# A change to a kernel

A Trainium2 kernel in raw Bass. Each change is traced through the code before it is run; then its result is given, and at the end why.

## The inputs

From the reference program:

~~~python
kernel_name = 'mk_lm_tower_d1_tok_ids4096_r4_ae824a'
~~~

The reference program's inputs, by name, type and shape:

~~~text
x: int32 [4, 1024]
mask_BS_i1_0: int32 [4, 1024]
mask_BS_i0_1: int32 [4, 1024]
L0_tok_weight: float32 [8000, 1024]
L0_tok_lora_A_cl: float32 [8000, 128]
L0_tok_lora_B_cl: float32 [128, 1024]
L0_tok_lora_A_lm: float32 [8000, 128]
L0_tok_lora_B_lm: float32 [128, 1024]
L0_tok_lora_A_cl_prime: float32 [8000, 128]
L0_tok_lora_B_cl_prime: float32 [128, 1024]
L0_attn_Wq: float32 [1024, 1024]
L0_attn_Wk: float32 [256, 1024]
L0_attn_Wv: float32 [256, 1024]
L0_attn_Wo: float32 [1024, 1024]
L0_ffn_up: float32 [16, 64, 256]
L0_ffn_down: float32 [16, 256, 64]
L0_ffn_perm: int32 [1024]
~~~

## The kernel

This version passes the check below. Parts that the changes do not touch are left out, as marked.

~~~python
import concourse.bass as bass
from concourse import mybir
from contextlib import ExitStack
F32 = mybir.dt.float32
F32R = mybir.dt.float32r
I32 = mybir.dt.int32
ALU = mybir.AluOpType
ACT = mybir.ActivationFunctionType
AX_X = mybir.AxisListType.X
P = 128
B, S, D = 4, 1024, 1024
V, R = 8000, 128
NH, NKV = 32, 8
HD = D // NH
GQ = NH // NKV
T = S // P
KT = D // P
H = S // 2
FH, FD, FM = 16, 64, 256
MT = 2 + NKV
SCALE = float(HD) ** -0.5
EPS = 1e-5
NEG = -2.0 ** 126
C_B, C_V, C_M, C_O, C_U, NCHUNK = 0, 4, 6, 16, 24, 28
STEPS = [(qh, kt) for qh in range(2) for kt in range(4 * (qh + 1))]
NSTEP = len(STEPS)
DIAG = [n for n, (qh, kt) in enumerate(STEPS) if kt >= 4 * qh]
PIECES = []
for _qt in range(T):
# ... lines 30 to 33 left out
    if _qt == 3:
        FIRST = len(PIECES)
NPIECE = len(PIECES)
USES = PIECES[:FIRST + 3] + [("T", 0)] + PIECES[FIRST + 3:] + [("T", 1)]
NUSE = len(USES)
MROWS = 4 * GQ
def before(k):
    return sum(u[0] == "P" for u in USES[:k])
WEIGHTED = [[-2, -1], [], [0], [1], [2, 3], [], [4], [5], [6], [7], [8], [9]]
def plan(first):
    width = [step_range(n)[1] for n in range(NSTEP)]
    begin = 3 if first else 0
    work = [[2 * width[n]] * 2 + [4 * width[m] for m in WEIGHTED[n] for _ in range(2)] +
            [0 if WEIGHTED[n] else IDLE] for n in range(NSTEP)]
    cost = [110 + (u[3] * u[5] if u[0] == "P" else 500) for u in USES]
    total, k, done, spent = sum(sum(x) for x in work[begin:]), 0, 0, 0
    result = []
    for n in range(NSTEP):
        row = []
        for x in work[n]:
            here = []
            while n >= begin and k < NUSE and done * total <= spent * sum(cost):
                here.append(k)
                done += cost[k]
                k += 1
            row.append(here)
            if n >= begin:
                spent += x
        result.append(row)
    result[-1][-1] += range(k, NUSE)
    return result
IDLE = 1500
F_PAIRS = [6, 0]
V_BANKS = [0, 1, 4, 5]
V_TURNS = {0: T - 2, 3: T - 1}
def step_range(n):
    qh, kt = STEPS[n]
    q0 = max(H * qh, P * kt)
    return q0, H * (qh + 1) - q0
PLAN = {first: plan(first) for first in (False, True)}
START = [[], []] + [list(range(NUSE * n // 10, NUSE * (n + 1) // 10)) for n in range(10)]
def program(nc, ids, mask1, mask0, table_w, table_a1, table_a23, chunks, down, cos, sin, perm_up, perm_down, out):
    with ExitStack() as ctx:
        def sb(name, shape, dt=F32):
            return ctx.enter_context(nc.sbuf_tensor(name, shape, dt))
        def sem(name):
            return ctx.enter_context(nc.semaphore(name))
        qk_dram = nc.dram_tensor("qk_dram", (2, MT * P, S), F32, kind="Internal").ap()
        y_dram = nc.dram_tensor("y_dram", (2 * D, S), F32, kind="Internal").ap()
        z_dram = nc.dram_tensor("z_dram", (D, S), F32, kind="Internal").ap()
        m_dram = nc.dram_tensor("m_dram", (2, 2, 2, MROWS, P), F32, kind="Internal").ap()
# ... lines 85 to 89 left out
        work = sb("work", [P, 3, GQ, H])
# ... lines 91 to 121 left out
        ps = ctx.enter_context(nc.psum_tensor("ps", [P, 8, 512], F32))
# ... lines 123 to 137 left out
        def hi(s):
            return ring[:, 2 * s, :]
        def lo(s):
            return ring[:, 2 * s + 1, :]
        def slot(c):
            if c < C_V:
                return b_w[:, c, 0, :], b_w[:, c, 1, :], 768
            if c == C_V + 1:
                return kst[:, 0, :], kst[:, 1, :], 1024
            s = {C_V: 3, C_M: 2, C_M + 1: 3}[c]
            return hi(s), lo(s), 1024
        def f32(ap):
            return ap.bitcast(F32)
# ... lines 151 to 158 left out
        w_lo = sem("w_lo")
# ... lines 160 to 204 left out
        op_ps = sem("op_ps")
        op_set = sem("op_set")
# ... lines 207 to 210 left out
        gel_set = sem("gel_set")
# ... lines 212 to 216 left out
        f_set = sem("f_set")
# ... lines 218 to 225 left out
        def _(sp):
            def gate(s, value):
                sp.wait_ge(s, value)
                sp.sem_inc(gate_sp, 1)
# ... lines 230 to 233 left out
            def load_chunk(b, c, u):
                gate(w_lo, b * NCHUNK + c + 1)
                sp.dma_start(raw[:, u, :], chunks[bass.ds(c, 1), :, :].rearrange("o p n -> (o p) n")).then_inc(raw_in[u], 16)
            def load_group(b, g, u, x):
                cols = slice(H * x, H * x + H)
                for row, half in ((0, 0), (1, 1), (2, 0)):
                    sp.dma_start(f32(ring[HD * row:HD * row + HD, 4 * u:4 * u + GQ, cols]),
                                 qk_dram[half, bass.ds((2 + g) * P, P), cols].rearrange("(j d) n -> d j n", d=HD)).then_inc(qk_in[u][x], 16)
                for row, half in ((0, 0), (1, 0), (2, 1)):
                    sp.dma_start(f32(kst[HD * row:HD * row + HD, u, cols]),
                                 qk_dram[half, bass.ds(g * HD, HD), cols]).then_inc(qk_in[u][x], 16)
            def max_rows(gi, u, x):
                gate(mx_rd, gi * NUSE + USES.index(("T", x)) + 3)
                sp.dma_start(m_dram[0, u, x, :, :], f32(m_hi[:, x, :])).then_inc(m_st, 16)
                sp.dma_start(m_dram[1, u, x, :, :], f32(m_lo[:, x, :])).then_inc(m_st, 16)
                gate(m_st, (gi * 2 + x + 1) * 32)
                for half in range(2):
                    sp.dma_start(f32(ring[96 + half:97 + half, 4 * u:4 * u + GQ, H * x:H * x + H]),
                                 m_dram[half, u, x, :, :].rearrange("(o j t) n -> o j (t n)", o=1, j=GQ)).then_inc(m_in[x], 16)
# ... lines 253 to 257 left out
            with sp.Fori(0, B) as b:
                for c in range(C_M, 10):
                    load_chunk(b, c, c % 2)
                def store(m):
                    for hf in range(2):
                        gate(p_lo, (b * MT + m) * 2 + hf + 3)
                        for x, src in ((0, r_hi), (1, r_lo)):
                            sp.dma_start(qk_dram[x, bass.ds(m * P, P), H * hf:H * hf + H], f32(src[:, hf, :])).then_inc(p_out[hf], 16)
                with sp.Fori(0, 2) as mm:
                    for u in range(2):
# ... lines 268 to 285 left out
                def group(g, u, ahead=True):
                    gi = b * NKV + g
                    max_rows(gi + 1, 1 - u, 0)
                    if ahead:
                        gate(st_ps, gi * NSTEP + 8)
                        load_group(b, g + 2, u, 0)
                        gate(st_ps, gi * NSTEP + NSTEP)
                        load_group(b, g + 2, u, 1)
                    max_rows(gi + 1, 1 - u, 1)
                with sp.Fori(0, 3) as gg:
                    for u in range(2):
                        group(gg * 2 + u, u)
                group(6, 0, ahead=False)
                for c in range(18, 20):
                    load_chunk(b, c, c % 2)
                gate(o_ps, (b + 1) * (2 * NKV))
                sp.dma_start(down_sb, down).then_inc(down_in, 16)
                with sp.Fori(0, 4) as n:
                    for u in range(2):
                        load_chunk(b, n * 2 + u + 20, u)
                with sp.Fori(0, T) as t:
                    gate(y_lo, (b * 2 + 1) * T + t + 3)
                    for x, src in enumerate((x_hi, x_lo)):
                        sp.dma_start(y_dram[D * x:D * x + D, bass.ds(t * P, P)].rearrange("(k p) n -> p k n", p=P),
                                     f32(src[:, :, bass.ds(t * P, P)])).then_inc(y_out, 16)
                for c in range(C_M):
                    load_chunk(b + 1, c, c % 2)
                gate(y_out, (b + 1) * (32 * T))
                for u in range(2):
                    gate(z_out[u], (b + 1) * (16 * FH // 4))
                for x in range(4):
                    cols = slice(2 * P * x, 2 * P * x + 2 * P)
                    sp.dma_start(z_sb[:, :, cols], z_dram[:, cols].rearrange("(k p) n -> p k n", p=P)).then_inc(z_in[x], 16)
                for t in range(T):
                    gate(f_set, b * T + t + 3)
                    sp.dma_start(out[bass.ds((b * T + t) * P, P), :], h[:, t, :]).then_inc(stored[t // 2], 16)
            for x in range(4):
                sp.wait_ge(stored[x], 32 * (B + 1))
        @block.gpsimd
        def _(pool):
# ... lines 326 to 342 left out
            def gate(s, value):
                pool.wait_ge(s, value)
                pool.sem_inc(gate_pool, 1)
            def split_lo(b, c, s, u):
                gate(w_hi, b * NCHUNK + c + 1)
                pool.tensor_tensor(lo(s), raw[:, u, :], f32(hi(s)), ALU.subtract).then_inc(w_lo, 1)
            def first_lo(b, c):
                dst_hi, dst_lo, n = slot(c)
                gate(w_hi, b * NCHUNK + c + 1)
                pool.tensor_tensor(dst_lo, raw[:, c % 2, 0:n], f32(dst_hi), ALU.subtract).then_inc(w_lo, 1)
            def lora_rows(t):
                u = t % 4
                for dst, table, k in ((a_rows[u][:, 0:R], table_a1, 0), (a_rows[u][:, R:3 * R], table_a23, 1)):
                    pool.indirect_dma_start(dst, None, table, bass.IndirectOffsetOnAxis(ap=a_now[:, t // 4, k, u:u + 1], axis=0)).then_inc(a_in[u], 16)
# ... lines 357 to 362 left out
            with pool.Fori(0, B) as b:
# ... lines 364 to 381 left out
                def rotated_lo(m, hf):
                    gate(p_hi, (b * MT + m) * 2 + hf + 1)
                    pool.tensor_tensor(r_lo[:, hf, :], r_cos[:, hf, :], f32(r_hi[:, hf, :]), ALU.subtract).then_inc(p_lo, 1)
# ... lines 385 to 392 left out
                def values(g, u):
                    pool.tensor_copy(vg[:, u, :, :], v_all[:, :, bass.ds(g * HD, HD)]).then_inc(vg_set, 1)
                def group(g, u, first=False, last=False):
                    gi = b * NKV + g
                    for n in range(NSTEP):
                        if n in DIAG:
                            gate(e_set, gi * NSTEP + n + 2)
                            pool.affine_select(out=work[:, n % 3, :, 0:P], in_=work[:, n % 3, :, 0:P], compare_op=ALU.is_ge,
                                               fill=0.0, base=0, pattern=[[0, GQ], [1, P]], channel_multiplier=-1).then_inc(e_mask, 1)
                        if n == 4 and not first:
                            split_attn(g - 1, 1)
                        if n == 5 and not last:
                            if not first:
                                gate(o_ps, gi * 2)
                            values(g + 1, 1 - u)
                        if n == 7:
                            split_attn(g, 0)
                        if last and n in (5, 6):
                            c = C_O + n - 5
                            split_lo(b, c, n - 5, c % 2)
                def split_attn(g, qh):
                    k = (b * NKV + g) * 2 + qh
                    gate(o_hi, k + 1)
                    col = x_lo[:, bass.ds(g, 1), H * qh:H * qh + H].rearrange("p o n -> p (o n)")
                    src = x_hi[:, bass.ds(g, 1), H * qh:H * qh + H].rearrange("p o n -> p (o n)")
                    pool.tensor_tensor(col, attn[:, qh, :], f32(src), ALU.subtract).then_inc(o_lo, 1)
                gate(v_set, (b + 1) * T + 4)
                values(0, 0)
                group(0, 0, first=True)
                with pool.Fori(0, 3) as gg:
                    group(gg * 2 + 1, 1)
                    group(gg * 2 + 2, 0)
                group(7, 1, last=True)
                split_attn(7, 1)
                for c in range(18, 20):
                    split_lo(b, c, c - 16, c % 2)
                with pool.Fori(0, 2) as nn:
                    for k in range(4):
                        split_lo(b, nn * 4 + 20 + k, k, k % 2)
                gate(y_out, (b + 1) * (32 * T))
                pool.wait_ge(pu_set, 1)
                pool.tensor_copy(a_now[:, 0, :, :], idx_all[:, 1:3, bass.ds((b + 1) * T, T // 2)]).then_inc(idx_cp, 1)
                gate(idx_cp, b * 3 + 4)
                def gather(hh):
                    pool.indirect_dma_start(f32(x_lo[:, hh % 4, :]), None, y_dram, bass.IndirectOffsetOnAxis(ap=pu[:, hh:hh + 1], axis=0)).then_inc(t_in[hh % 4], 16)
                for hh in range(4):
                    gather(hh)
                for pp in range(FH // 2):
                    for hh in (2 * pp, 2 * pp + 1):
                        if hh + 4 < FH:
                            gate(up_ps, (b * (FH // 2) + pp) * 4 + 3 + hh % 2)
                            gather(hh + 4)
                    if 2 <= pp < 6:
                        lora_rows(pp - 2)
# ... lines 447 to 449 left out
                    pool.indirect_dma_start(z_dram, bass.IndirectOffsetOnAxis(ap=pd[:, pp:pp + 1], axis=0),
                                            d_out[:, pp % 2, :], None).then_inc(z_out[pp % 2], 16)
                for c in range(C_V, C_M):
                    first_lo(b + 1, c)
# ... lines 454 to 456 left out
        def _(act):
# ... lines 458 to 460 left out
            def gate(s, value):
                act.wait_ge(s, value)
                act.sem_inc(gate_act, 1)
            def split_hi(b, pair, s, u):
                gate(raw_in[u], (b * (NCHUNK // 2) + pair + 1) * 16)
                act.activation(hi(s), raw[:, u, :], ACT.Copy).then_inc(w_hi, 1)
            def first_hi(b, c):
                dst_hi, _, n = slot(c)
                gate(raw_in[c % 2], (b * (NCHUNK // 2) + c // 2 + 1) * 16)
                act.activation(dst_hi, raw[:, c % 2, 0:n], ACT.Copy).then_inc(w_hi, 1)
            def root(ln, t):
                gate(ln_ve, ln * T + t + 1)
                act.activation(sd[:, t:t + 1], ve[:, t:t + 1], ACT.Sqrt).then_inc(ln_sd, 1)
            def stream_hi(ln, t, pair):
                gate(y_ps, ln * T + t + 1)
                act.activation(x_hi[:, :, P * t:P * t + P], ps[:, pair:pair + 2, :].rearrange("p a (k n) -> p (a k) n", n=P), ACT.Copy).then_inc(y_hi, 1)
            def lora_hi(b, t):
                gate(at_ps, b * T + t + 1)
                act.activation(a_t[t % 2][:, 0, :], ps[:, t % 2, 0:3 * R], ACT.Copy).then_inc(at_hi, 1)
# ... lines 480 to 485 left out
            with act.Fori(0, B) as b:
# ... lines 487 to 502 left out
                def rotated_hi(m, hf):
                    gate(p_add, (b * MT + m) * 2 + hf + 1)
                    act.wait_ge(p_out[hf], (b * MT + m + 1) * 32)
                    act.activation(r_hi[:, hf, :], r_cos[:, hf, :], ACT.Copy).then_inc(p_hi, 1)
# ... lines 507 to 515 left out
                def group(g, first=False, last=False):
                    gi = b * NKV + g
                    for n in range(NSTEP):
                        w = step_range(n)[1]
                        if first and n == 2:
                            gate(p_lo, (b + 1) * (2 * MT) + 2)
                        act.wait_ge(st_ps, gi * NSTEP + n + 1)
                        act.activation(work[:, n % 3, :, 0:w], ps[:, 0:GQ, 0:w], ACT.Exp, scale=SCALE).then_inc(e_set, 1)
                        if n == 2 and not first:
                            attn_hi(g - 1, 1)
                        if n == 6:
                            attn_hi(g, 0)
                        if last and n in (4, 5):
                            split_hi(b, C_O // 2, n - 4, n - 4)
                def attn_hi(g, qh):
                    gate(o_nm, (b * NKV + g) * 2 + qh + 2)
                    act.activation(x_hi[:, bass.ds(g, 1), H * qh:H * qh + H].rearrange("p o n -> p (o n)"),
                                   attn[:, qh, :], ACT.Copy).then_inc(o_hi, 1)
# ... lines 534 to 537 left out
                group(7, last=True)
                attn_hi(7, 1)
                gate(st_ps, (b + 1) * (NKV * NSTEP))
                for c in range(18, 20):
                    split_hi(b, c // 2, c - 16, c % 2)
                def next_hi(c):
                    gate(op_ps, (b * 4 + (c - 20) // 2 + 1) * T)
                    split_hi(b, c // 2, c % 4, c % 2)
                for c in range(20, 26):
                    next_hi(c)
                ln = b * 2 + 1
                for t in range(T + 2):
                    if t < T:
                        root(ln, t)
                    else:
                        next_hi(26 + t - T)
                    if t >= 2:
                        stream_hi(ln, t - 2, 4 + 2 * (t % 2))
                for pp in range(FH // 2):
                    for c, done in {3: ((0, 2),), 5: ((1, 4),), 6: ((2, 6),), 7: ((3, 6),)}.get(pp, ()):
                        gate(up_ps, (b * (FH // 2) + done) * 4)
                        first_hi(b + 1, c)
                    for hf in range(2):
                        for e in range(2):
                            n = (b * (FH // 2) + pp) * 4 + 2 * hf + e
                            act.wait_ge(up_ps, n + 1)
                            if pp and e == 0:
                                act.wait_ge(dn_ps, (b * (FH // 2) + pp - 1) * 2 + hf + 1)
                            act.activation(gel[:, 2 * hf + e, :, :], ps[:, 2 * e:2 * e + 2, :], ACT.Gelu).then_inc(gel_set, 1)
                gate(up_ps, (b + 1) * (2 * FH))
                first_hi(b + 1, C_V)
                first_hi(b + 1, C_V + 1)
                for t in range(2):
                    lora_hi(b + 1, t)
        @block.vector
        def _(dve):
            v = nc.vector
            dve.sem_inc(h_set, 2)
            dve.sem_inc(y_lo, 2)
            dve.sem_inc(p_out[0], 32)
# ... lines 578 to 583 left out
            def gate(s, value):
                dve.wait_ge(s, value)
                dve.sem_inc(gate_dve, 1)
            chain = [0]
            def link(ins):
                chain[0] += 1
                ins.then_inc(prep, 1)
                dve.wait_ge(prep, chain[0])
            dve.wait_ge(loaded, 3 * 16)
            link(v.memset(mx[:], NEG))
            link(v.tensor_tensor(idx_raw[:, 1, :], idx_raw[:, 1, :], idx_raw[:, 0, :], ALU.mult))
# ... lines 595 to 598 left out
            v.tensor_scalar(idx_all[:, :, 0:B * T], idx_raw[:], 0, V - 1, ALU.max, ALU.min).then_inc(idx_ok, 1)
            dve.wait_ge(tables_in, 4 * 16)
            v.tensor_scalar(pu[FD:P, :], pu[FD:P, :], D, None, ALU.add).then_inc(pu_set, 1)
            def tile_stats(ln, t, k):
                v.bn_stats(out=stats[:, t, k, :], in_=h[:, t, H * k:H * k + H]).then_inc(st_set, 1)
            def tile_mean(ln, t):
                gate(st_set, (ln * T + t) * 2 + 2)
                v.bn_aggr(out=mv[:, t, :], in_=stats[:, t, :, :].rearrange("p k s -> p (k s)")).then_inc(mv_set, 1)
            def tile_var(ln, t):
                gate(mv_set, ln * T + t + 1)
                v.tensor_scalar(ve[:, t:t + 1], mv[:, t, 1:2], EPS, None, ALU.add).then_inc(ln_ve, 1)
            def newton(ln, t, step):
                n = ln * T + t
# ... lines 612 to 623 left out
            def normalise(ln, t):
                gate(ln_nw, (ln * T + t) * 4 + 4)
                v.tensor_scalar(y[:, t % 2, :], h[:, t, :], mv[:, t, 0:1], rstd[:, t:t + 1], ALU.subtract, ALU.mult).then_inc(y_set, 1)
            def layernorm_step(ln, t, extra=None):
                small = [lambda k=k: newton(ln, t - 1, k) for k in range(4)] if t >= 1 else [lambda: None] * 4
                big = []
                if t < T:
                    big = [lambda: tile_stats(ln, t, 0), lambda: tile_stats(ln, t, 1)]
                if extra:
                    big.append(extra)
                for k in range(4):
                    small[k]()
                    if big:
                        big.pop(0)()
                if t < T:
                    tile_mean(ln, t)
                if t >= 1:
                    normalise(ln, t - 1)
                if t < T:
                    tile_var(ln, t)
            def stream_lo(ln, t, pair):
                gate(y_hi, ln * T + t + 1)
                cols = slice(P * t, P * t + P)
                v.tensor_tensor(x_lo[:, :, cols], ps[:, pair:pair + 2, :].rearrange("p a (k n) -> p (a k) n", n=P),
                                f32(x_hi[:, :, cols]), ALU.subtract).then_inc(y_lo, 1)
            def lora_lo(b, t):
                gate(at_hi, b * T + t + 1)
                v.tensor_tensor(a_t[t % 2][:, 1, :], ps[:, t % 2, 0:3 * R], f32(a_t[t % 2][:, 0, :]), ALU.subtract).then_inc(at_lo, 1)
            for t in range(2):
                lora_lo(0, t)
            with dve.Fori(0, B) as b:
                for t in range(T + 1):
                    n = b * T + t
                    if t >= 3:
                        stream_lo(b * 2, t - 3, 6)
                    if t < T:
                        gate(w_in[t % 4], (b * 2 + t // 4 + 1) * 16)
                        gate(emb_ps, n + 1)
                        two = 2 + 2 * (t % 2)
                        v.scalar_tensor_tensor(h[:, t, :], ps[:, two:two + 2, :].rearrange("p a n -> p (a n)"), 2.0, h[:, t, :],
                                               ALU.mult, ALU.add).then_inc(h_set, 1)
                        gate(h_set, n + 3)
                    layernorm_step(b * 2, t, (lambda: lora_lo(b, t + 2)) if t + 2 < T else None)
                for t in (T - 2, T - 1):
                    stream_lo(b * 2, t, 6)
                def rotate(m, u, hf, between=()):
                    fill = list(between)
                    def one():
                        if fill:
                            maximum(0, 0, fill.pop(0))
                    r = (b * MT + m) * 2 + hf
                    gate(p_lo, r + 1)
                    gate(p_ps, r + 1)
                    bank = ps[:, 2 * u + hf, :]
                    v.tensor_tensor(r_sin[:, hf, :], bank, sin_sb[:, H * hf:H * hf + H], ALU.mult).then_inc(p_sin, 1)
                    v.tensor_tensor(r_cos[:, hf, :], bank, cos_sb[:, H * hf:H * hf + H], ALU.mult).then_inc(p_cos, 1)
                    one()
                    gate(p_sin, r + 1)
                    v.stream_shuffle(r_swap, r_sin[:, hf, :], [i ^ 1 for i in range(32)]).then_inc(p_swap, 1)
                    one()
                    gate(p_cos, r + 1)
                    gate(p_swap, r + 1)
                    v.tensor_tensor(r_cos[:, hf, :], r_cos[:, hf, :], r_swap, ALU.add).then_inc(p_add, 1)
                    while fill:
                        one()
                def maximum(g, u, k):
# ... lines 690 to 702 left out
                    else:
                        x = USES[k][1]
                        gate(m_ps, gi * 2 + x + 1)
                        v.tensor_copy(m_hi[:, x, :], bank[0:MROWS, 0:P]).then_inc(m_h, 1)
                        gate(m_h, gi * 2 + x + 1)
                        v.tensor_tensor(m_lo[:, x, :], bank[0:MROWS, 0:P], f32(m_hi[:, x, :]), ALU.subtract).then_inc(mx_rd, 1)
                def normalise_attn(g, qh, between=()):
                    fill = list(between)
                    def one():
                        if fill:
                            maximum(*fill.pop(0))
                    k = (b * NKV + g) * 2 + qh
                    gate(o_ps, k + 1)
                    gate(o_lo, k + 1)
                    v.transpose(rden[:].rearrange("p c i -> p (c i)"), ps[:, 5, :]).then_inc(o_rd, 1)
                    one()
                    gate(o_rd, k * 3 + 1)
                    v.reciprocal(rcol[:], rden[:, :, 0:1]).then_inc(o_rd, 1)
                    one()
                    gate(o_rd, k * 3 + 2)
                    v.transpose(rden[:], rcol[:].to_broadcast([P, H // HD, HD])).then_inc(o_rd, 1)
                    one()
                    gate(o_rd, k * 3 + 3)
                    v.tensor_tensor(attn[:, qh, :], ps[:, 4, :], rden[:].rearrange("p c i -> p (c i)"), ALU.mult).then_inc(o_nm, 1)
                    while fill:
                        one()
# ... lines 729 to 734 left out
                def group(g, u, first=False, last=False):
                    for n in range(NSTEP):
                        todo = [] if last else [(g + 1, 1 - u, k) for here in PLAN[first][n] for k in here]
                        if n == 1 and not first:
                            normalise_attn(g - 1, 1, todo)
                        elif n == 5:
                            normalise_attn(g, 0, todo)
                        else:
                            for use in todo:
                                maximum(*use)
                group(0, 0, first=True)
                with dve.Fori(0, 3) as gg:
                    group(gg * 2 + 1, 1)
                    group(gg * 2 + 2, 0)
                group(7, 1, last=True)
                normalise_attn(7, 1)
                def add_output(n, t, bank):
                    cols = h[:, t, bass.ds(n * 256, 256)]
                    gate(op_ps, (b * 4 + n) * T + t + 1)
                    v.tensor_tensor(cols, ps[:, bank, 0:256], cols, ALU.add).then_inc(op_set, 1)
                with dve.Fori(0, 3) as n:
                    for t in range(T):
                        add_output(n, t, t)
                for t in range(T + 1):
                    if t >= 3:
                        stream_lo(b * 2 + 1, t - 3, 4 + 2 * ((t - 3) % 2))
                    if t < T:
                        add_output(3, t, t % 4)
                        gate(op_set, (b * 4 + 3) * T + t + 1 + 8)
                    layernorm_step(b * 2 + 1, t)
                for t in (T - 2, T - 1):
                    stream_lo(b * 2 + 1, t, 4 + 2 * (t % 2))
                for pp in range(FH // 2):
                    u = pp % 2
                    if pp >= 2:
                        gate(z_out[u], (b * (FH // 4) + pp // 2) * 16)
                    for hf in range(2):
                        gate(dn_ps, (b * (FH // 2) + pp) * 2 + hf + 1)
                        v.tensor_copy(d_out[:, u, H * hf:H * hf + H], ps[:, 4 + 2 * u + hf, :]).then_inc(dn_set, 1)
                for t in range(2):
                    lora_lo(b + 1, t)
                with dve.Fori(0, T // 2) as tt:
                    for u in range(2):
                        row = h[:, bass.ds(tt * 2 + u, 1), :].rearrange("p o n -> p (o n)")
                        gate(f_ps, b * T + tt * 2 + u + 1)
                        v.tensor_tensor(row, ps[:, F_PAIRS[u]:F_PAIRS[u] + 2, :].rearrange("p a n -> p (a n)"), row, ALU.add).then_inc(f_set, 1)
        @block.tensor
        def _(pe):
            mm_ = nc.tensor.matmul
            def gate(s, value):
                pe.wait_ge(s, value)
                pe.sem_inc(gate_pe, 1)
            pe.wait_ge(consts, 7)
            def halves(lhs_hi, lhs_lo, rhs_hi, rhs_lo):
                return ((lhs_hi, rhs_hi), (lhs_lo, rhs_hi), (lhs_hi, rhs_lo))
            def turn_stream(ln, t, pair, ahead):
                n = ln * T + t
                pe.wait_ge(y_set, n + 1)
                pe.wait_ge(y_lo, n + 3 - ahead)
                for k in range(KT):
                    last = nc.tensor.transpose(ps[:, pair + k // 4, P * (k % 4):P * (k % 4) + P], y[:, t % 2, P * k:P * k + P], ident[:])
                last.then_inc(y_ps, 1)
            def turn_rows(b, t):
                pe.wait_ge(a_in[t % 4], (b * 2 + t // 4 + 1) * 32)
                for k in range(3):
                    last = nc.tensor.transpose(ps[:, t % 2, R * k:R * k + R], a_rows[t % 4][:, R * k:R * k + R], ident[:])
                last.then_inc(at_ps, 1)
            def embed(b, t):
                u = t % 2
                n = b * T + t
                pe.wait_ge(at_lo, n + 1)
                pe.wait_ge(h_set, n + 1)
                for c in range(4):
                    dst = ps[:, 2 + 2 * u + c // 2, 256 * (c % 2):256 * (c % 2) + 256]
                    terms = [(l, r) for k in range(3) for l, r in halves(
                        a_t[u][:, 0, R * k:R * k + R], a_t[u][:, 1, R * k:R * k + R],
                        b_w[:, c, 0, 256 * k:256 * k + 256], b_w[:, c, 1, 256 * k:256 * k + 256])]
                    for k, (l, r) in enumerate(terms):
                        last = mm_(dst, l, r, start=k == 0, stop=k == len(terms) - 1)
                last.then_inc(emb_ps, 1)
            def first_tiles(b):
                turn_rows(b, 0)
                turn_rows(b, 1)
                pe.wait_ge(w_lo, b * NCHUNK + C_V + 2)
                embed(b, 0)
                embed(b, 1)
            first_tiles(0)
            with pe.Fori(0, B) as b:
                pe.wait_ge(f_set, b * T + 2)
                turn_rows(b, 2)
                for t in range(2, T):
                    if t < T - 1:
                        turn_rows(b, t + 1)
                    embed(b, t)
                    turn_stream(b * 2, t - 2, 6, 1)
                pe.wait_ge(w_lo, b * NCHUNK + C_M + 2)
                for t in range(T):
                    if t == 2:
                        pe.wait_ge(h_set, (b + 1) * T + 2)
                    pe.wait_ge(y_lo, b * 2 * T + t + 3)
                    pe.wait_ge(v_set, b * T + t + 1)
# ... lines 836 to 845 left out
                def projection(m, u, hf, uses=()):
                    r = (b * MT + m) * 2 + hf
                    pe.wait_ge(p_lo, r + 1)
                    terms = [(l, rr) for k in range(KT) for l, rr in halves(
                        hi(2 + u)[:, P * k:P * k + P], lo(2 + u)[:, P * k:P * k + P],
                        x_hi[:, k, H * hf:H * hf + H], x_lo[:, k, H * hf:H * hf + H])]
                    for k, (l, rr) in enumerate(terms):
                        last = mm_(ps[:, 2 * u + hf, :], l, rr, start=k == 0, stop=k == len(terms) - 1)
                        if k % 6 == 2 and k // 6 < len(uses):
                            maximum(0, 0, uses[k // 6], 0)
                    last.then_inc(p_ps, 1)
                def maximum(g, u, k, half):
                    gi = b * NKV + g
                    bank = ps[:, 6 + k % 2, :]
                    if USES[k][0] == "P":
# ... lines 861 to 864 left out
                        if n == FIRST:
                            pe.wait_ge(qk_in[u][1], (b * (NKV // 2) + half + 1) * 96)
                        pe.wait_ge(mx_rd, gi * NUSE + k + 1)
                        for j in range(heads):
                            last = mm_(bank[:, w * j:w * j + w], ring[0:96, 4 * u + j0 + j, P * qt:P * qt + P], kst[0:96, u, H * kh:H * kh + w],
# ... lines 870 to 907 left out
                def weighted(g, u, n, sums):
                    gi = b * NKV + g
                    qh, kt = STEPS[n]
                    q0, w = step_range(n)
                    c0 = q0 - H * qh
                    if not sums:
                        if n == 0:
                            pe.wait_ge(vg_set, gi + 1)
                        if kt == 0:
                            pe.wait_ge(o_nm, gi * 2 + qh + 1)
                        pe.wait_ge(e_set, gi * NSTEP + n + 2)
                        if n in DIAG:
                            pe.wait_ge(e_mask, gi * len(DIAG) + DIAG.index(n) + 1)
                    bank, lhs = (5, ones[:]) if sums else (4, vg[:, u, kt, :])
                    for j in range(GQ):
                        last = mm_(ps[HD * j:HD * j + HD, bank, c0:c0 + w], lhs, work[:, n % 3, j, 0:w],
                                   start=kt == 0, stop=kt == 4 * qh + 3, skip_group_check=True)
                    if sums and kt == 4 * qh + 3:
                        last.then_inc(o_ps, 1)
                def group(g, u, own, half, first=False, last=False):
                    for n in range(NSTEP):
                        todo = list(PLAN[first][n])
                        def maxima():
                            for k in todo.pop(0):
                                if not last:
                                    maximum(g + 1, 1 - u, k, half)
                        for pair in range(2):
                            maxima()
                            scores(g, u, n, own, pair)
                        for m in WEIGHTED[n]:
                            for sums in (False, True):
                                maxima()
                                if m >= 0:
                                    weighted(g, u, m, sums)
                                elif not first:
                                    weighted(g - 1, 1 - u, NSTEP + m, sums)
                        maxima()
# ... lines 945 to 948 left out
                group(7, 1, 3, 4, last=True)
                for n in (NSTEP - 2, NSTEP - 1):
                    weighted(7, 1, n, False)
                    weighted(7, 1, n, True)
                gate(o_lo, (b + 1) * (2 * NKV) + 1)
                def output(n, nu, t, bank, read):
                    pe.wait_ge(op_set, (b * 4 + n) * T + read)
                    terms = [(l, r) for k in range(KT) for l, r in halves(
                        x_hi[:, k, P * t:P * t + P], x_lo[:, k, P * t:P * t + P],
                        hi(2 * nu + k // 4)[:, 256 * (k % 4):256 * (k % 4) + 256],
                        lo(2 * nu + k // 4)[:, 256 * (k % 4):256 * (k % 4) + 256])]
                    for k, (l, r) in enumerate(terms):
                        last = mm_(ps[:, bank, 0:256], l, r, start=k == 0, stop=k == len(terms) - 1)
                    last.then_inc(op_ps, 1)
                for n in range(3):
                    pe.wait_ge(w_lo, b * NCHUNK + C_O + n * 2 + 2 + 2)
                    for t in range(T):
                        if n == 0 and t == 4:
                            pe.wait_ge(o_lo, (b + 1) * (2 * NKV) + 2)
                        output(n, n % 2, t, t, t + 1)
                pe.wait_ge(w_lo, b * NCHUNK + C_O + 6 + 2 + 2)
                for t in range(T):
                    output(3, 1, t, t % 4, t + 1 if t < 4 else t + 5)
                    if t >= 2:
                        turn_stream(b * 2 + 1, t - 2, 4 + 2 * (t % 2), 2)
                for t in (T - 2, T - 1):
                    turn_stream(b * 2 + 1, t, 4 + 2 * (t % 2), 2)
                pe.wait_ge(y_lo, (b * 2 + 2) * T + 2)
                pe.wait_ge(down_in, (b + 1) * 16)
                pe.wait_ge(w_lo, b * NCHUNK + NCHUNK + 2)
                def up(pp, hf):
                    for e in range(2):
                        hh = 2 * pp + e
                        if hf == 0:
                            pe.wait_ge(t_in[hh % 4], (b * (FH // 4) + hh // 4 + 1) * 16)
                        pe.wait_ge(gel_set, (b * (FH // 2) + pp) * 4 + 2 * hf + e + 1)
                        for m in range(2):
                            w0 = FM * (hh % 4) + P * m
                            for k, w in enumerate((hi(hh // 4), lo(hh // 4))):
                                last = mm_(ps[:, 2 * e + m, :], w[:, w0:w0 + P], x_lo[:, hh % 4, H * hf:H * hf + H], start=k == 0, stop=k == 1)
                        last.then_inc(up_ps, 1)
                def downward(pp, hf):
                    n = (b * (FH // 2) + pp) * 2 + hf
                    pe.wait_ge(dn_set, n + 1)
                    pe.wait_ge(gel_set, (b * (FH // 2) + pp) * 4 + 2 * hf + 4)
                    for m in range(2):
                        for e in range(2):
                            w0 = ((2 * pp + e) * 2 + m) * FD
                            last = mm_(ps[FD * e:FD * e + FD, 4 + 2 * (pp % 2) + hf, :], down_sb[:, w0:w0 + FD],
                                       gel[:, 2 * hf + e, m, :], start=m == 0, stop=m == 1, skip_group_check=True)
                    last.then_inc(dn_ps, 1)
                for pp in range(FH // 2):
                    up(pp, 0)
                    if pp:
                        downward(pp - 1, 1)
                    up(pp, 1)
                    downward(pp, 0)
                downward(FH // 2 - 1, 1)
                pe.wait_ge(gel_set, (b + 1) * (2 * FH) + 2)
                pe.wait_ge(dn_set, (b + 1) * FH + 2)
                first_tiles(b + 1)
                pe.wait_ge(at_lo, (b + 1) * T + 2)
                pe.wait_ge(dn_set, (b + 1) * FH + 4)
                for t in range(T):
                    if t % 2 == 0:
                        pe.wait_ge(z_in[t // 2], (b + 1) * 16)
                    pe.wait_ge(f_set, b * T + t + 1)
                    for k in range(KT):
                        last = nc.tensor.transpose(ps[:, F_PAIRS[t % 2] + k // 4, P * (k % 4):P * (k % 4) + P], z_sb[:, k, P * t:P * t + P], ident[:])
                    last.then_inc(f_ps, 1)
def _tiles(w, rows):
    k, n = w.shape[0] // P, w.shape[1] // rows
    return w.reshape(k, P, n, rows).transpose(2, 1, 0, 3).reshape(n, P, k * rows)
def kernel(**inputs):
# ... lines 1023 to 1026 left out
    def columns(x):
        return np.ascontiguousarray(x.reshape(B * T, P).T)
    pairs = np.arange(HD).reshape(2, HD // 2).T.reshape(-1)
    def paired(w):
        return w.reshape(-1, HD, D)[:, pairs, :].reshape(-1, D)
# ... lines 1032 to 1044 left out
    cos = np.tile(np.repeat(np.cos(ang).T, 2, 0), (4, 1)).astype(np.float32)
    sin = (np.tile(np.repeat(np.sin(ang).T, 2, 0), (4, 1)) * np.tile(np.array([[1.0], [-1.0]]), (64, 1))).astype(np.float32)
    perm = a["L0_ffn_perm"].astype(np.int32) if a["L0_ffn_perm"].dtype != np.int32 else a["L0_ffn_perm"]
    perm_up = np.tile(perm.reshape(FH, FD), (1, 2)).T
# ... lines 1049 to 1057 left out
    for name, arr in arrays.items():
        arr = np.ascontiguousarray(arr)
        feeds[f"{name}_dram"] = arr
        aps.append(nc.dram_tensor(f"{name}_dram", arr.shape, mybir.dt.from_np(arr.dtype), kind="ExternalInput").ap())
    out = nc.dram_tensor("out_dram", (B * S, D), F32, kind="ExternalOutput").ap()
# ... lines 1063 to 1066 left out
~~~

## The check

Each version is built for the chip and then run in the instruction-level simulator with its race detector on. The run must end, and the outputs must be finite and agree with the reference within bounds. A version can fail by a data race, a semaphore race, a deadlock, NaN or inf, wrong values, a read of memory that it has not written, or a refusal by the build. The simulator fills memory that was never written with NaN and refuses most reads of bytes that still belong to an earlier tile.

## Change 1, to the kernel above

~~~diff
--- before.py
+++ after.py
@@ -46,13 +46,13 @@
     work = [[2 * width[n]] * 2 + [4 * width[m] for m in WEIGHTED[n] for _ in range(2)] +
             [0 if WEIGHTED[n] else IDLE] for n in range(NSTEP)]
     cost = [110 + (u[3] * u[5] if u[0] == "P" else 500) for u in USES]
-    total, k, done, spent = sum(sum(x) for x in work[begin:]), 0, 0, 0
+    total, k, done, spent = sum(sum(x) for x in work[begin:]) - 4 * width[WEIGHTED[-1][-1]], 0, 0, 0
     result = []
     for n in range(NSTEP):
         row = []
         for x in work[n]:
             here = []
-            while n >= begin and k < NUSE and done * total <= spent * sum(cost):
+            while n >= begin and k < NUSE - 1 and done * total <= spent * sum(cost):
                 here.append(k)
                 done += cost[k]
                 k += 1
@@ -62,8 +62,8 @@
         result.append(row)
     result[-1][-1] += range(k, NUSE)
     return result
-IDLE = 1500
-F_PAIRS = [6, 0]
+IDLE = 2500
+F_PAIRS = [0, 6]
 V_BANKS = [0, 1, 4, 5]
 V_TURNS = {0: T - 2, 3: T - 1}
 def step_range(n):
@@ -300,7 +300,7 @@
                     load_chunk(b, c, c % 2)
                 gate(o_ps, (b + 1) * (2 * NKV))
                 sp.dma_start(down_sb, down).then_inc(down_in, 16)
-                with sp.Fori(0, 4) as n:
+                with sp.Fori(0, 3) as n:
                     for u in range(2):
                         load_chunk(b, n * 2 + u + 20, u)
                 with sp.Fori(0, T) as t:
@@ -308,6 +308,8 @@
                     for x, src in enumerate((x_hi, x_lo)):
                         sp.dma_start(y_dram[D * x:D * x + D, bass.ds(t * P, P)].rearrange("(k p) n -> p k n", p=P),
                                      f32(src[:, :, bass.ds(t * P, P)])).then_inc(y_out, 16)
+                for c in range(C_U + 2, NCHUNK):
+                    load_chunk(b, c, c % 2)
                 for c in range(C_M):
                     load_chunk(b + 1, c, c % 2)
                 gate(y_out, (b + 1) * (32 * T))
@@ -424,11 +426,10 @@
                     group(gg * 2 + 2, 0)
                 group(7, 1, last=True)
                 split_attn(7, 1)
-                for c in range(18, 20):
-                    split_lo(b, c, c - 16, c % 2)
-                with pool.Fori(0, 2) as nn:
-                    for k in range(4):
-                        split_lo(b, nn * 4 + 20 + k, k, k % 2)
+                for c in range(18, C_U):
+                    split_lo(b, c, c % 4, c % 2)
+                for c in range(C_U, C_U + 2):
+                    split_lo(b, c, c % 4, c % 2)
                 gate(y_out, (b + 1) * (32 * T))
                 pool.wait_ge(pu_set, 1)
                 pool.tensor_copy(a_now[:, 0, :, :], idx_all[:, 1:3, bass.ds((b + 1) * T, T // 2)]).then_inc(idx_cp, 1)
@@ -437,6 +438,8 @@
                     pool.indirect_dma_start(f32(x_lo[:, hh % 4, :]), None, y_dram, bass.IndirectOffsetOnAxis(ap=pu[:, hh:hh + 1], axis=0)).then_inc(t_in[hh % 4], 16)
                 for hh in range(4):
                     gather(hh)
+                for c in range(C_U + 2, NCHUNK):
+                    split_lo(b, c, c % 4, c % 2)
                 for pp in range(FH // 2):
                     for hh in (2 * pp, 2 * pp + 1):
                         if hh + 4 < FH:
@@ -541,18 +544,20 @@
                 for c in range(18, 20):
                     split_hi(b, c // 2, c - 16, c % 2)
                 def next_hi(c):
+                    split_hi(b, c // 2, c % 4, c % 2)
+                for c in range(20, 24):
                     gate(op_ps, (b * 4 + (c - 20) // 2 + 1) * T)
-                    split_hi(b, c // 2, c % 4, c % 2)
-                for c in range(20, 26):
                     next_hi(c)
                 ln = b * 2 + 1
                 for t in range(T + 2):
+                    if t >= 2:
+                        stream_hi(ln, t - 2, 4 + 2 * (t % 2))
                     if t < T:
                         root(ln, t)
                     else:
-                        next_hi(26 + t - T)
-                    if t >= 2:
-                        stream_hi(ln, t - 2, 4 + 2 * (t % 2))
+                        next_hi(C_U + t - T)
+                for c in range(C_U + 2, NCHUNK):
+                    next_hi(c)
                 for pp in range(FH // 2):
                     for c, done in {3: ((0, 2),), 5: ((1, 4),), 6: ((2, 6),), 7: ((3, 6),)}.get(pp, ()):
                         gate(up_ps, (b * (FH // 2) + done) * 4)
@@ -564,11 +569,11 @@
                             if pp and e == 0:
                                 act.wait_ge(dn_ps, (b * (FH // 2) + pp - 1) * 2 + hf + 1)
                             act.activation(gel[:, 2 * hf + e, :, :], ps[:, 2 * e:2 * e + 2, :], ACT.Gelu).then_inc(gel_set, 1)
+                for t in range(2):
+                    lora_hi(b + 1, t)
                 gate(up_ps, (b + 1) * (2 * FH))
                 first_hi(b + 1, C_V)
                 first_hi(b + 1, C_V + 1)
-                for t in range(2):
-                    lora_hi(b + 1, t)
         @block.vector
         def _(dve):
             v = nc.vector
@@ -652,6 +657,7 @@
             for t in range(2):
                 lora_lo(0, t)
             with dve.Fori(0, B) as b:
+                lora_lo(b, 2)
                 for t in range(T + 1):
                     n = b * T + t
                     if t >= 3:
@@ -663,7 +669,7 @@
                         v.scalar_tensor_tensor(h[:, t, :], ps[:, two:two + 2, :].rearrange("p a n -> p (a n)"), 2.0, h[:, t, :],
                                                ALU.mult, ALU.add).then_inc(h_set, 1)
                         gate(h_set, n + 3)
-                    layernorm_step(b * 2, t, (lambda: lora_lo(b, t + 2)) if t + 2 < T else None)
+                    layernorm_step(b * 2, t, (lambda: lora_lo(b, t + 2)) if 2 < t + 2 < T else None)
                 for t in (T - 2, T - 1):
                     stream_lo(b * 2, t, 6)
                 def rotate(m, u, hf, between=()):
@@ -748,19 +754,20 @@
                     group(gg * 2 + 2, 0)
                 group(7, 1, last=True)
                 normalise_attn(7, 1)
-                def add_output(n, t, bank):
+                def add_output(n, t, bank, count):
                     cols = h[:, t, bass.ds(n * 256, 256)]
-                    gate(op_ps, (b * 4 + n) * T + t + 1)
+                    gate(op_ps, b * 4 * T + count + 1)
                     v.tensor_tensor(cols, ps[:, bank, 0:256], cols, ALU.add).then_inc(op_set, 1)
-                with dve.Fori(0, 3) as n:
+                with dve.Fori(0, 2) as n:
                     for t in range(T):
-                        add_output(n, t, t)
+                        add_output(n, t, t, n * T + t)
                 for t in range(T + 1):
                     if t >= 3:
                         stream_lo(b * 2 + 1, t - 3, 4 + 2 * ((t - 3) % 2))
                     if t < T:
-                        add_output(3, t, t % 4)
-                        gate(op_set, (b * 4 + 3) * T + t + 1 + 8)
+                        for n in (2, 3):
+                            add_output(n, t, (2 * t + n) % 4, 2 * T + 2 * t + n - 2)
+                        gate(op_set, (b * 4 + 2) * T + 2 * t + 2 + 8)
                     layernorm_step(b * 2 + 1, t)
                 for t in (T - 2, T - 1):
                     stream_lo(b * 2 + 1, t, 4 + 2 * (t % 2))
@@ -771,8 +778,8 @@
                     for hf in range(2):
                         gate(dn_ps, (b * (FH // 2) + pp) * 2 + hf + 1)
                         v.tensor_copy(d_out[:, u, H * hf:H * hf + H], ps[:, 4 + 2 * u + hf, :]).then_inc(dn_set, 1)
-                for t in range(2):
-                    lora_lo(b + 1, t)
+                        if pp == FH // 2 - 1:
+                            lora_lo(b + 1, hf)
                 with dve.Fori(0, T // 2) as tt:
                     for u in range(2):
                         row = h[:, bass.ds(tt * 2 + u, 1), :].rearrange("p o n -> p (o n)")
@@ -812,20 +819,20 @@
                     for k, (l, r) in enumerate(terms):
                         last = mm_(dst, l, r, start=k == 0, stop=k == len(terms) - 1)
                 last.then_inc(emb_ps, 1)
-            def first_tiles(b):
-                turn_rows(b, 0)
-                turn_rows(b, 1)
-                pe.wait_ge(w_lo, b * NCHUNK + C_V + 2)
-                embed(b, 0)
-                embed(b, 1)
-            first_tiles(0)
+            turn_rows(0, 0)
+            turn_rows(0, 1)
+            pe.wait_ge(w_lo, C_V + 2)
+            embed(0, 0)
+            embed(0, 1)
             with pe.Fori(0, B) as b:
-                pe.wait_ge(f_set, b * T + 2)
+                pe.wait_ge(f_set, b * T + 1)
                 turn_rows(b, 2)
                 for t in range(2, T):
                     if t < T - 1:
                         turn_rows(b, t + 1)
                     embed(b, t)
+                    if t == 2:
+                        pe.wait_ge(f_set, b * T + 2)
                     turn_stream(b * 2, t - 2, 6, 1)
                 pe.wait_ge(w_lo, b * NCHUNK + C_M + 2)
                 for t in range(T):
@@ -952,7 +959,7 @@
                     weighted(7, 1, n, True)
                 gate(o_lo, (b + 1) * (2 * NKV) + 1)
                 def output(n, nu, t, bank, read):
-                    pe.wait_ge(op_set, (b * 4 + n) * T + read)
+                    pe.wait_ge(op_set, b * 4 * T + read + 8)
                     terms = [(l, r) for k in range(KT) for l, r in halves(
                         x_hi[:, k, P * t:P * t + P], x_lo[:, k, P * t:P * t + P],
                         hi(2 * nu + k // 4)[:, 256 * (k % 4):256 * (k % 4) + 256],
@@ -960,25 +967,29 @@
                     for k, (l, r) in enumerate(terms):
                         last = mm_(ps[:, bank, 0:256], l, r, start=k == 0, stop=k == len(terms) - 1)
                     last.then_inc(op_ps, 1)
-                for n in range(3):
+                for n in range(2):
                     pe.wait_ge(w_lo, b * NCHUNK + C_O + n * 2 + 2 + 2)
                     for t in range(T):
                         if n == 0 and t == 4:
                             pe.wait_ge(o_lo, (b + 1) * (2 * NKV) + 2)
-                        output(n, n % 2, t, t, t + 1)
+                        output(n, n, t, t, n * T + t - 7)
                 pe.wait_ge(w_lo, b * NCHUNK + C_O + 6 + 2 + 2)
                 for t in range(T):
-                    output(3, 1, t, t % 4, t + 1 if t < 4 else t + 5)
+                    for n in (2, 3):
+                        output(n, n % 2, t, (2 * t + n) % 4, T + 4 if t < 2 else 2 * T + 2 * t + n - 5)
+                    if t == 2:
+                        pe.wait_ge(op_set, (b * 4 + 2) * T + 8)
                     if t >= 2:
                         turn_stream(b * 2 + 1, t - 2, 4 + 2 * (t % 2), 2)
                 for t in (T - 2, T - 1):
                     turn_stream(b * 2 + 1, t, 4 + 2 * (t % 2), 2)
                 pe.wait_ge(y_lo, (b * 2 + 2) * T + 2)
                 pe.wait_ge(down_in, (b + 1) * 16)
-                pe.wait_ge(w_lo, b * NCHUNK + NCHUNK + 2)
                 def up(pp, hf):
                     for e in range(2):
                         hh = 2 * pp + e
+                        if hf == 0 and hh % 4 == 0:
+                            pe.wait_ge(w_lo, b * NCHUNK + C_U + hh // 4 + 1 + 2)
                         if hf == 0:
                             pe.wait_ge(t_in[hh % 4], (b * (FH // 4) + hh // 4 + 1) * 16)
                         pe.wait_ge(gel_set, (b * (FH // 2) + pp) * 4 + 2 * hf + e + 1)
@@ -1003,10 +1014,14 @@
                         downward(pp - 1, 1)
                     up(pp, 1)
                     downward(pp, 0)
+                pe.wait_ge(gel_set, (b + 1) * (2 * FH) + 1)
+                turn_rows(b + 1, 0)
+                turn_rows(b + 1, 1)
                 downward(FH // 2 - 1, 1)
-                pe.wait_ge(gel_set, (b + 1) * (2 * FH) + 2)
+                pe.wait_ge(w_lo, (b + 1) * NCHUNK + C_V + 2)
                 pe.wait_ge(dn_set, (b + 1) * FH + 2)
-                first_tiles(b + 1)
+                embed(b + 1, 0)
+                embed(b + 1, 1)
                 pe.wait_ge(at_lo, (b + 1) * T + 2)
                 pe.wait_ge(dn_set, (b + 1) * FH + 4)
                 for t in range(T):
~~~

### Trace

1. Hunks in order.
- `plan`: smaller `total`, bound `k < NUSE - 1`, `IDLE` 2500. Moves maxima between slots of `PLAN`.
- `F_PAIRS` becomes `[0, 6]`: the final transposes use banks 0,1 for even t and 6,7 for odd t.
- SP: chunks 26 and 27 load after the `y_dram` stores. Touches `raw`, `raw_in`, `w_lo`.
- Pool: split order unrolled; 26 and 27 follow the first four gathers.
- ACT: `op_ps` gate only for chunks 20..23; `stream_hi` before `root`; `lora_hi(b+1)` before the C_V chunks.
- DVE: `lora_lo(b, 2)` hoisted; output columns n=2 and 3 interleaved per t; `lora_lo(b+1, hf)` inside pp=7.
- PE: matching interleave, `first_tiles` split up, `f_set` waits split, `w_lo` waits per quarter inside `up`.

2. Plan. PE and DVE both read `PLAN[first]`, so the order of uses is the same on each. Row lengths are unchanged. `WEIGHTED[-1][-1]` is 9, STEPS[9] is (1,5), width 384, so 1536 is subtracted and `total` stays positive. `range(k, NUSE)` appends whatever remains, so no use is lost, and the last use, ("T",1), always falls in the final slot of n=11.
Can this block? DVE's `normalise_attn` at n=1 needs `o_ps` from the weighted steps issued in n=0. At n=5 it needs step 3, issued in n=4 (`[2, 3]`). Both precede that row on PE. `max_rows(gi + 1, 1 - u, 1)` comes last in SP's group, after `st_ps` reaches NSTEP, so a late T1 delays it without a cycle. The bodies of `maximum` and `scores` are partly left out. The printed `mx_rd` wait counts uses in an order that has not changed. Closed as far as printed.

3. Output banks on PE. `op_set` starts at 8: the old wait `(b*4+n)*T + t+1` and the gate's `+ 8` agree on this. For n=0,1 the new wait is b*32 + (n*8+t-7) + 8 = b*32+n*8+t+1, the same as before.
For the interleave, t=0 uses banks 2,3 and t=1 banks 0,1. `T + 4` asks for 12 adds done, which are n=0 entirely and n=1 t=0..3, so banks 0..3 are read. At t=2, n=2 (bank 2) asks for 16+4+2-5=17 adds; the 17th is index 16, n=2 t=0, bank 2. n=3 asks for 18, index 17, bank 3. t=3, n=2 asks for 19, index 18, which is t=1 in bank 0. t=7, n=3 asks for 28, index 27: t=5, n=3, bank 13%4=1, and the bank written is 17%4=1. These match.
`turn_stream` first touches bank 4 at t=2, behind `op_set >= (b*4+2)*T + 8`, 16 adds, so n=1's banks 4..7 are read.

4. DVE counts. Index 2T+2t+n-2 plus 1 matches PE's issue order. The gate `(b*4+2)*T + 2*t + 2 + 8` makes all four column blocks of tile t final before `tile_stats`. `stream_hi(t-2)` overwrites `x_hi` columns of tile t-2 after `y_ps`, which follows outputs t on PE. All n for t-2 are then complete, because matmuls complete in program order (the Trainium skill, TensorE). The hazard closes for `x_lo` as well, via `y_hi`.

5. ACT reorder: can `stream_hi(t-2)` ahead of `root(t)` deadlock? At t=2, PE's `turn_stream(0)` needs `y_set` from `normalise(0)` in DVE step 1, which needs `root(0)` and the outputs of t=1. None needs `root(2)`. In the middle, t=5: `turn_stream(3)` needs `normalise(3)` in DVE step 4, which needs `root(3)` and `stream_lo(1)`, whose `y_hi` ACT gave at t=3. At the end, t=9: `stream_hi(7)` needs `normalise(7)` at DVE step 8 and `root(7)`, done at t=7. No cycle.

6. Ring slots without the gate. Chunks 24,25 go to slots 0,1, read by n=2 outputs up to t=7. ACT issues 24 after `stream_hi(6)`, which waited for `y_ps` of `turn_stream(6)`, issued after the whole output loop. So those reads are over. 26,27 go to slots 2,3 and come later still. 20..23 retain gates at T and 2T, matching n=0 and n=1 finished. Pool's `split_lo` follows `w_hi`.

7. Chunk flow. SP's load of 24 needs chunk 22's low part; ACT's 22 waits only for n=0,1 outputs. SP's load of 26 needs chunk 24's low part, which Pool makes before its `y_out` gate. The `y_out` stores precede 26 on SP. Pool then gathers, then needs `w_hi` for 26, which ACT makes once `raw` arrives. The next batch's chunk 0 needs 26's low part, ahead of Pool's pp loop. The order of `w_hi`, `w_lo` and `raw_in` stays by chunk number.
On PE, `up` at hh=0,4,8,12 waits for b*28+24+hh//4+3: the initial 2 plus chunks through 24+hh//4. It reads `hi(hh // 4)`, the slot c%4 of that chunk. Closed.

8. Early `turn_rows(b+1, 0/1)` into banks 0,1. `gel_set` starts at 2 (`up` waits 1 at first use, with two bank pairs). The value (b+1)*32+1 means 31 Gelus, all but the last, which reads banks 2,3. Banks 0,1 are free. `downward(7,1)` then waits for (b*8+7)*4+2+4=(b+1)*32+2, all Gelus, so `embed(b+1,0)` into 2,3 is safe. `dn_set` at (b+1)*16+2, with 4 initial, leaves at most pp=7's banks 6,7 unread, so `embed(b+1,1)` into 4,5 is safe.
Deadlock? DVE after `d_out` hf=0 of pp=7 waits `at_hi`. ACT reaches `lora_hi` after its last Gelu, whose inputs PE issued earlier. PE's `turn_rows` needs `a_in` from Pool's pp=2,3. `downward(7,1)` does not need DVE's hf=1 copy. Closed. Chunks 4,5 come after `lora_hi` on ACT, and PE's embed needs only chunks 0..3 (`C_V + 2`).

9. Final transposes with swapped pairs. t=0 writes banks 0,1 after `at_lo >= (b+1)*T+2`, so both `lora_lo` reads are done. t=1 writes 6,7 after all `dn_set`. In the next trip, `f_set >= b*T+1` with 2 initial means tiles 0..6 are read, so banks 0,1 (t=6) are free for `turn_rows(b,2)` and `(b,3)`. Banks 6,7 (t=7) are protected by `f_set >= b*T+2` before `turn_stream`. `embed` in between uses 2..5 only.

10. `lora_lo(b, 2)` before DVE waits for `emb_ps`: does it overwrite `a_t[0]` under `embed(b,0)`? It gates on `at_hi >= b*T+3`, which follows `at_ps` from `turn_rows(b,2)`, issued on PE after both embeds. The order is carried. A cycle through ACT would need `root(ln,0)` ahead of `lora_hi(b,2)`. The old DVE already ran `lora_lo(b,2)` before `tile_var(0)`, as the extra in step 0 precedes `tile_mean`, so such an ACT order would have blocked the passing version. ACT's lines there are left out.

11. Remaining doubt: buffer declarations are partly left out, so aliasing of `a_t` with an FFN buffer cannot be excluded; no printed line shows it. The riskiest new access is `turn_rows(b+1, 0/1)` in banks 0,1 before the last Gelu, closed by `gel_set >= (b+1)*(2*FH)+1`. No fault is found; the forecast is a pass.

Verdict before the run: it passes the check (chance of passing: 84 in 100).

### Result

The version passed the check.

## Why change 1 passed

A near version deadlocked:

~~~text
DeadlockException: Deadlock detected!
simulate(): machine quiescent with 5 timeline(s) still parked — deadlock:
  Core 0: SP waits for PL, PL waits for SP.
  The program has branches, so an instruction said to be still to come may never run.
  Core 0: SP is stuck at I-696 (EventSemaphore, just before kernel.py:236): w_lo (Sem109) is 27 and must be >= 28. PL I-1062 (TensorTensor, kernel.py:352) adds 1 on each pass of its loop, and PL is stuck in that loop at I-1517; 21 more instructions would add to it.
[cut]
~~~

From that version to this one:

~~~diff
--- before.py
+++ after.py
@@ -301,5 +301,5 @@
                 gate(o_ps, (b + 1) * (2 * NKV))
                 sp.dma_start(down_sb, down).then_inc(down_in, 16)
-                with sp.Fori(0, 4) as n:
+                with sp.Fori(0, 3) as n:
                     for u in range(2):
                         load_chunk(b, n * 2 + u + 20, u)
@@ -309,4 +309,6 @@
                         sp.dma_start(y_dram[D * x:D * x + D, bass.ds(t * P, P)].rearrange("(k p) n -> p k n", p=P),
                                      f32(src[:, :, bass.ds(t * P, P)])).then_inc(y_out, 16)
+                for c in range(C_U + 2, NCHUNK):
+                    load_chunk(b, c, c % 2)
                 for c in range(C_M):
                     load_chunk(b + 1, c, c % 2)
@@ -427,5 +429,6 @@
                 for c in range(18, C_U):
                     split_lo(b, c, c % 4, c % 2)
-                split_lo(b, C_U, 0, 0)
+                for c in range(C_U, C_U + 2):
+                    split_lo(b, c, c % 4, c % 2)
                 gate(y_out, (b + 1) * (32 * T))
                 pool.wait_ge(pu_set, 1)
@@ -436,5 +439,5 @@
                 for hh in range(4):
                     gather(hh)
-                for c in range(C_U + 1, NCHUNK):
+                for c in range(C_U + 2, NCHUNK):
                     split_lo(b, c, c % 4, c % 2)
                 for pp in range(FH // 2):
~~~

The fragile place is the ring of waits between SP's chunk loads, Pool's `split_lo` and the `y_dram` stores. `load_chunk` gates on `w_lo >= b * NCHUNK + c + 1`. With an initial 2, implied by the counts (that line is left out), chunk c needs the low part of chunk c-2. Pool's `gate(y_out, (b + 1) * (32 * T))` needs SP's stores.

In the near version SP loaded 20 to 27 before the stores, while Pool made only the chunks up to 24 before its `y_out` gate. The message says `w_lo` "is 27 and must be >= 28". That is 2 plus chunks 0 to 24, and a wait for c = 27, which needs chunk 25. Chunk 25 lay behind Pool's gate, and SP could not reach the stores. The message names SP and PL; PL's I-1517 is not printed, but between chunks 24 and 25 the `y_out` gate is the only wait in Pool's code that SP feeds.

Here `with sp.Fori(0, 3) as n:` stops at chunk 25, the stores follow, and 26 and 27 load after them. Pool also makes 24 and 25 before the gate. By the counts either edit alone would break the cycle (not run). The kernel before the change loaded all eight early too, but its Pool split all eight before `y_out`. The deciding rule comes from the code's waits.

On a chip. No chip run of this version is shown, and a pass in the simulator leaves that open.

The trace in hindsight. The forecast was right. Step 7 decided it: "The `y_out` stores precede 26 on SP", with chunk 24 made before Pool's gate. It did not spell out that 27 needs chunk 25, the pair the near version broke, though its c-2 rule covers it.

Step 1's "smaller `total`" is false for `PLAN[False]`: 1536 is subtracted, but the larger `IDLE` adds 1000 in each of rows 1 and 5, so that total grows by 464. It shrinks, by 536, only for `PLAN[True]`, which begins at row 3. Nothing later rests on it.

Step 2 is false for one call: "after st_ps reaches NSTEP" does not hold in `group(6, 0, ahead=False)`, which skips the `st_ps` gates.

The bank, `op_set`, `gel_set`, `dn_set` and `f_set` counts recompute correctly. Starting values in steps 3, 8 and 9 are inferred, since those lines are left out. Steps 2 and 10 lean on partly unprinted `maximum`, `scores` and ACT lines; the pass settles these and step 11's aliasing doubt for the simulator only.

To carry over. When buffer refills or their splits move across a wait for another engine's stores, list for each refill issued ahead of those stores which earlier chunk it waits for, and check that this chunk is finished before the first engine blocks on the stores.
